# Lag of the output projection in the attention block's software pipeline, with the matching adjustments to the last head's overlap with the next layer norm

A Trainium2 kernel in raw Bass, reviewed for correctness before it was run.

## The reference

~~~python
import numpy as np
import jax
import jax.numpy as jnp
def _softmax(x, axis=-1):
    return jax.nn.softmax(x, axis=axis)
def _gelu(x):
    return jax.nn.gelu(x, approximate=True)
def _silu(x):
    return jax.nn.silu(x)
def _sigmoid(x):
    return jax.nn.sigmoid(x)
def _layernorm(x, axis=-1, eps=1e-05):
    m = jnp.mean(x, axis=axis, keepdims=True)
    v = jnp.var(x, axis=axis, keepdims=True)
    return (x - m) / jnp.sqrt(v + eps)
def _scatter_add(tgt, idx, src, axis=0):
    return tgt.at[idx].add(src)
def _segment_sum(src, seg, n):
    return jax.ops.segment_sum(src, seg, n)
kernel_name = 'mk_macaron_d2_jaxref_r8_6a3c23'
def setup_inputs(seed: int=0):
    np.random.seed(seed)
    _w = jnp.asarray
    def _L0_attn_setup():
        import jax, jax.numpy as jnp
        import numpy as np
        Q_DIM = 512
        N_HEADS = 32
        HEAD_DIM = 128
        INNER = N_HEADS * HEAD_DIM
        EPS = 1e-06
        def rms_norm(x, w):
            xf = x.astype(jnp.float32)
            var = jnp.mean(xf * xf, axis=-1, keepdims=True)
            return (w.astype(jnp.float32) * xf * jax.lax.rsqrt(var + EPS)).astype(x.dtype)
        key = jax.random.key(seed)
        ks = jax.random.split(key, 12)
        s = 1.0 / np.sqrt(Q_DIM)
        return {'hidden_states': jax.random.normal(ks[0], (2, 256, Q_DIM), dtype=jnp.float32), 'Wq': jax.random.normal(ks[1], (Q_DIM, INNER), dtype=jnp.float32) * s, 'bq': jnp.zeros((INNER,), dtype=jnp.float32), 'Wk': jax.random.normal(ks[2], (Q_DIM, INNER), dtype=jnp.float32) * s, 'bk': jnp.zeros((INNER,), dtype=jnp.float32), 'Wv': jax.random.normal(ks[3], (Q_DIM, INNER), dtype=jnp.float32) * s, 'bv': jnp.zeros((INNER,), dtype=jnp.float32), 'Wo': jax.random.normal(ks[4], (INNER, Q_DIM), dtype=jnp.float32) * s, 'bo': jnp.zeros((Q_DIM,), dtype=jnp.float32), 'gq': jnp.ones((INNER,), dtype=jnp.float32), 'gk': jnp.ones((INNER,), dtype=jnp.float32)}
    _L0_attn_in = _L0_attn_setup()
    def _L0_ffn_setup():
        import jax, jax.numpy as jnp
        import numpy as np
        M = 512
        K = 512
        def _make_2to4_mask(key, shape):
            scores = jax.random.normal(key, shape)
            g = scores.reshape(shape[0], shape[1] // 4, 4)
            rank = jnp.argsort(jnp.argsort(-jnp.abs(g), axis=-1), axis=-1)
            return (rank < 2).reshape(shape).astype(jnp.float32)
        key = jax.random.key(seed)
        k_x, k_w12, k_b12, k_w3, k_b3, k_m = jax.random.split(key, 6)
        x = jax.random.normal(k_x, (4, 256, K), dtype=jnp.float32)
        w12_dense = jax.random.normal(k_w12, (2 * M, K), dtype=jnp.float32) * (1.0 / np.sqrt(K))
        mask12 = _make_2to4_mask(k_m, (2 * M, K))
        w12 = w12_dense * mask12
        b12 = jax.random.normal(k_b12, (2 * M,), dtype=jnp.float32) * 0.01
        w3 = jax.random.normal(k_w3, (M, M), dtype=jnp.float32) * (1.0 / np.sqrt(M))
        b3 = jax.random.normal(k_b3, (M,), dtype=jnp.float32) * 0.01
        return {'x': x, 'w12': w12, 'b12': b12, 'w3': w3, 'b3': b3}
    _L0_ffn_in = _L0_ffn_setup()
    def _L1_attn_setup():
        import jax, jax.numpy as jnp
        import numpy as np
        B, S, HID = (2, 512, 512)
        H, HKV, D = (32, 8, 128)
        G = H // HKV
        EPS = 1e-06
        def _reference_tuple_inner(hidden_states, Wq, bq, Wk, bk, Wv, bv, Wo, M, z):
            b, s, _ = hidden_states.shape
            q = (hidden_states @ Wq.T + bq).reshape(b, s, H, D)
            k = (hidden_states @ Wk.T + bk).reshape(b, s, HKV, D)
            v = (hidden_states @ Wv.T + bv).reshape(b, s, HKV, D)
            sig_q = jax.nn.elu(q) + 1.0
            sig_k = jax.nn.elu(k) + 1.0
            q_sel = sig_q[:, :, ::G, :]
            num = jnp.einsum('bshd,hde->bshe', q_sel, M)
            den = jnp.einsum('bshd,hd->bsh', q_sel, z)[..., None] + EPS
            retrieved = num / den
            out_heads = jnp.repeat(retrieved, G, axis=2)
            output = out_heads.reshape(b, s, H * D) @ Wo.T
            M_new = M + jnp.einsum('bshd,bshe->hde', sig_k, v)
            z_new = z + sig_k.sum(axis=(0, 1))
            return (output, M_new, z_new)
        key = jax.random.key(seed)
        ks = jax.random.split(key, 10)
        s = 0.02
        return {'hidden_states': jax.random.normal(ks[0], (B, S, HID), jnp.float32), 'Wq': jax.random.normal(ks[1], (H * D, HID), jnp.float32) * s, 'bq': jnp.zeros((H * D,), jnp.float32), 'Wk': jax.random.normal(ks[2], (HKV * D, HID), jnp.float32) * s, 'bk': jnp.zeros((HKV * D,), jnp.float32), 'Wv': jax.random.normal(ks[3], (HKV * D, HID), jnp.float32) * s, 'bv': jnp.zeros((HKV * D,), jnp.float32), 'Wo': jax.random.normal(ks[4], (HID, H * D), jnp.float32) * s, 'M': jax.random.normal(ks[5], (HKV, D, D), jnp.float32), 'z': jax.random.uniform(ks[6], (HKV, D), jnp.float32) * 100.0 + 1.0}
    _L1_attn_in = _L1_attn_setup()
    def _L1_ffn_setup():
        import jax, jax.numpy as jnp
        import numpy as np
        HIDDEN = 512
        INTER = 1376
        def _ternary_quantize(w):
            scale = jnp.mean(jnp.abs(w))
            return jnp.clip(jnp.round(w / scale), -1.0, 1.0) * scale
        key = jax.random.key(seed)
        kx, kg, ku, kd = jax.random.split(key, 4)
        x = jax.random.normal(kx, (2, 256, HIDDEN), dtype=jnp.float32)
        w_gate = _ternary_quantize(jax.random.normal(kg, (INTER, HIDDEN), dtype=jnp.float32) * 0.02)
        w_up = _ternary_quantize(jax.random.normal(ku, (INTER, HIDDEN), dtype=jnp.float32) * 0.02)
        w_down = _ternary_quantize(jax.random.normal(kd, (HIDDEN, INTER), dtype=jnp.float32) * 0.02)
        return {'x': x, 'w_gate': w_gate, 'w_up': w_up, 'w_down': w_down}
    _L1_ffn_in = _L1_ffn_setup()
    _d = {'L0_attn_hidden_states': _L0_attn_in['hidden_states'], 'L0_attn_Wq': _L0_attn_in['Wq'], 'L0_attn_bq': _L0_attn_in['bq'], 'L0_attn_Wk': _L0_attn_in['Wk'], 'L0_attn_bk': _L0_attn_in['bk'], 'L0_attn_Wv': _L0_attn_in['Wv'], 'L0_attn_bv': _L0_attn_in['bv'], 'L0_attn_Wo': _L0_attn_in['Wo'], 'L0_attn_bo': _L0_attn_in['bo'], 'L0_attn_gq': _L0_attn_in['gq'], 'L0_attn_gk': _L0_attn_in['gk'], 'L0_ffn_w12': _L0_ffn_in['w12'], 'L0_ffn_b12': _L0_ffn_in['b12'], 'L0_ffn_w3': _L0_ffn_in['w3'], 'L0_ffn_b3': _L0_ffn_in['b3'], 'L1_attn_Wq': _L1_attn_in['Wq'], 'L1_attn_bq': _L1_attn_in['bq'], 'L1_attn_Wk': _L1_attn_in['Wk'], 'L1_attn_bk': _L1_attn_in['bk'], 'L1_attn_Wv': _L1_attn_in['Wv'], 'L1_attn_bv': _L1_attn_in['bv'], 'L1_attn_Wo': _L1_attn_in['Wo'], 'L1_attn_M': _L1_attn_in['M'], 'L1_attn_z': _L1_attn_in['z'], 'L1_ffn_w_gate': _L1_ffn_in['w_gate'], 'L1_ffn_w_up': _L1_ffn_in['w_up'], 'L1_ffn_w_down': _L1_ffn_in['w_down']}
    _x0 = _d['L0_attn_hidden_states']
    _d['L0_attn_hidden_states'] = jax.random.normal(jax.random.fold_in(jax.random.key(seed), 1), (1, 1024, 512), dtype=_x0.dtype)
    del _x0
    return _d
def reference(L0_attn_hidden_states, L0_attn_Wq, L0_attn_bq, L0_attn_Wk, L0_attn_bk, L0_attn_Wv, L0_attn_bv, L0_attn_Wo, L0_attn_bo, L0_attn_gq, L0_attn_gk, L0_ffn_w12, L0_ffn_b12, L0_ffn_w3, L0_ffn_b3, L1_attn_Wq, L1_attn_bq, L1_attn_Wk, L1_attn_bk, L1_attn_Wv, L1_attn_bv, L1_attn_Wo, L1_attn_M, L1_attn_z, L1_ffn_w_gate, L1_ffn_w_up, L1_ffn_w_down):
    def _L0_attn_ref(hidden_states, Wq, bq, Wk, bk, Wv, bv, Wo, bo, gq, gk):
        import jax, jax.numpy as jnp
        import numpy as np
        Q_DIM = 512
        N_HEADS = 32
        HEAD_DIM = 128
        INNER = N_HEADS * HEAD_DIM
        EPS = 1e-06
        def rms_norm(x, w):
            xf = x.astype(jnp.float32)
            var = jnp.mean(xf * xf, axis=-1, keepdims=True)
            return (w.astype(jnp.float32) * xf * jax.lax.rsqrt(var + EPS)).astype(x.dtype)
        B, S, _ = hidden_states.shape
        q = hidden_states @ Wq + bq
        k = hidden_states @ Wk + bk
        v = hidden_states @ Wv + bv
        q = rms_norm(q, gq)
        k = rms_norm(k, gk)
        q = q.reshape(B, S, N_HEADS, HEAD_DIM).transpose(0, 2, 1, 3)
        k = k.reshape(B, S, N_HEADS, HEAD_DIM).transpose(0, 2, 1, 3)
        v = v.reshape(B, S, N_HEADS, HEAD_DIM).transpose(0, 2, 1, 3)
        scale = 1.0 / np.sqrt(HEAD_DIM)
        attn = jnp.einsum('bhqd,bhkd->bhqk', q.astype(jnp.float32), k.astype(jnp.float32)) * scale
        attn = jax.nn.softmax(attn, axis=-1)
        out = jnp.einsum('bhqk,bhkd->bhqd', attn, v.astype(jnp.float32))
        out = out.transpose(0, 2, 1, 3).reshape(B, S, INNER).astype(hidden_states.dtype)
        return out @ Wo + bo
    def _L0_ffn_ref(x, w12, b12, w3, b3):
        import jax, jax.numpy as jnp
        import numpy as np
        M = 512
        K = 512
        def _make_2to4_mask(key, shape):
            scores = jax.random.normal(key, shape)
            g = scores.reshape(shape[0], shape[1] // 4, 4)
            rank = jnp.argsort(jnp.argsort(-jnp.abs(g), axis=-1), axis=-1)
            return (rank < 2).reshape(shape).astype(jnp.float32)
        x12 = jnp.einsum('bsk,mk->bsm', x, w12) + b12
        x1, x2 = jnp.split(x12, 2, axis=-1)
        x4 = jax.nn.silu(x1) * x2
        return jnp.einsum('bsm,nm->bsn', x4, w3) + b3
    def _L1_attn_ref(hidden_states, Wq, bq, Wk, bk, Wv, bv, Wo, M, z):
        import jax, jax.numpy as jnp
        import numpy as np
        B, S, HID = (2, 512, 512)
        H, HKV, D = (32, 8, 128)
        G = H // HKV
        EPS = 1e-06
        def _reference_tuple_inner(hidden_states, Wq, bq, Wk, bk, Wv, bv, Wo, M, z):
            b, s, _ = hidden_states.shape
            q = (hidden_states @ Wq.T + bq).reshape(b, s, H, D)
            k = (hidden_states @ Wk.T + bk).reshape(b, s, HKV, D)
            v = (hidden_states @ Wv.T + bv).reshape(b, s, HKV, D)
            sig_q = jax.nn.elu(q) + 1.0
            sig_k = jax.nn.elu(k) + 1.0
            q_sel = sig_q[:, :, ::G, :]
            num = jnp.einsum('bshd,hde->bshe', q_sel, M)
            den = jnp.einsum('bshd,hd->bsh', q_sel, z)[..., None] + EPS
            retrieved = num / den
            out_heads = jnp.repeat(retrieved, G, axis=2)
            output = out_heads.reshape(b, s, H * D) @ Wo.T
            M_new = M + jnp.einsum('bshd,bshe->hde', sig_k, v)
            z_new = z + sig_k.sum(axis=(0, 1))
            return (output, M_new, z_new)
        return _reference_tuple_inner(hidden_states, Wq, bq, Wk, bk, Wv, bv, Wo, M, z)[0]
    def _L1_ffn_ref(x, w_gate, w_up, w_down):
        import jax, jax.numpy as jnp
        import numpy as np
        HIDDEN = 512
        INTER = 1376
        def _ternary_quantize(w):
            scale = jnp.mean(jnp.abs(w))
            return jnp.clip(jnp.round(w / scale), -1.0, 1.0) * scale
        xf = x.astype(jnp.float32) / 128.0
        gate = jnp.einsum('bsh,ih->bsi', xf, w_gate)
        up = jnp.einsum('bsh,ih->bsi', xf, w_up)
        inter = jax.nn.silu(gate) * up
        inter_q = jnp.trunc(jnp.clip(inter * 128.0, -128.0, 127.0)).astype(jnp.int8)
        down = jnp.einsum('bsi,hi->bsh', inter_q.astype(jnp.float32), w_down)
        out = jnp.trunc(jnp.clip(down * 128.0, -128.0, 127.0)).astype(jnp.int8)
        return out
    x = L0_attn_hidden_states
    x = x + 0.5 * _L0_ffn_ref(_layernorm(x, axis=-1), L0_ffn_w12, L0_ffn_b12, L0_ffn_w3, L0_ffn_b3)
    x = x + _L0_attn_ref(_layernorm(x, axis=-1), L0_attn_Wq, L0_attn_bq, L0_attn_Wk, L0_attn_bk, L0_attn_Wv, L0_attn_bv, L0_attn_Wo, L0_attn_bo, L0_attn_gq, L0_attn_gk)
    x = x + 0.5 * _L0_ffn_ref(_layernorm(x, axis=-1), L0_ffn_w12, L0_ffn_b12, L0_ffn_w3, L0_ffn_b3)
    x = x + 0.5 * _L1_ffn_ref(_layernorm(x, axis=-1), L1_ffn_w_gate, L1_ffn_w_up, L1_ffn_w_down)
    x = x + _L1_attn_ref(_layernorm(x, axis=-1), L1_attn_Wq, L1_attn_bq, L1_attn_Wk, L1_attn_bk, L1_attn_Wv, L1_attn_bv, L1_attn_Wo, L1_attn_M, L1_attn_z)
    x = x + 0.5 * _L1_ffn_ref(_layernorm(x, axis=-1), L1_ffn_w_gate, L1_ffn_w_up, L1_ffn_w_down)
    return x
_drawn_inputs = setup_inputs
def setup_inputs(seed=0):
    import zlib
    import numpy as np
    out = dict(_drawn_inputs(seed))
    spreads = {'L0_attn_bq': (0.0, 0.424),
     'L0_attn_bk': (0.0, 0.8),
     'L0_attn_bv': (0.0, 0.1),
     'L0_attn_bo': (0.0, 0.1),
     'L0_attn_gq': (1.0, 0.584),
     'L0_attn_gk': (1.0, 0.582),
     'L1_attn_bq': (0.0, 2.0),
     'L1_attn_bk': (0.0, 0.1),
     'L1_attn_bv': (0.0, 0.1)}
    factors = {'L0_ffn_b12': 8.0,
     'L0_ffn_b3': 3.872,
     'L1_attn_Wq': 188.672,
     'L1_attn_Wo': 64.0,
     'L1_attn_M': 64.0,
     'L1_attn_z': 200.0}
    for name, (base, spread) in spreads.items():
        noise = np.random.default_rng([zlib.crc32(name.encode()), seed]).standard_normal(out[name].shape)
        drawn = base * np.exp(spread * noise) if base else spread * noise
        out[name] = jnp.asarray(drawn.astype(out[name].dtype))
    for name, factor in factors.items():
        out[name] = (out[name] * factor).astype(out[name].dtype)
    return out
~~~

## The kernel before

This version passed the check below.

Parts that the change does not touch are left out, as marked.

~~~python
from contextlib import ExitStack
import concourse.bass as bass
from concourse import mybir
F32 = mybir.dt.float32
F32R = mybir.dt.float32r
ALU = mybir.AluOpType
ACT = mybir.ActivationFunctionType
AX = mybir.AxisListType
P = 128
TOK = 1024
DM = 512
NT = TOK // P
KB = DM // P
HALF = 512
NH = TOK // HALF
CHUNK = 1024
FIRST = CHUNK // DM
FFN1_BANK = 2
AHEAD = 2
LN_EPS = 1e-5
RMS_EPS = 1e-6
HEADS = 32
HD = 128
INNER = HEADS * HD
GROUP = HALF // HD
NGROUPS = HEADS // GROUP
M0 = 512
MB0 = M0 // P
INTER = 1376
IB = (INTER + P - 1) // P
QSCALE = 128.0
ROUND = float(2 ** 23)
KVH = 8
REP = HEADS // KVH
MZ = HD + 2
HEADW = KB * HD + MZ
RET_EPS = 1e-6
LINE = 64
# ... lines 39 to 44 left out
class Core:
    def __init__(self, nc, ctx):
# ... lines 47 to 49 left out
        self.cols_in = ctx.enter_context(nc.semaphore("cols_in"))
        self.tail_stored = ctx.enter_context(nc.semaphore("tail_stored"))
        self.x = ctx.enter_context(nc.sbuf_tensor("x", [P, NT, DM], F32))
        self.ident = ctx.enter_context(nc.sbuf_tensor("ident", [P, P], F32))
# ... lines 54 to 56 left out
        self.second_raw = ctx.enter_context(nc.sbuf_tensor("second_raw", [P, CHUNK], F32))
        self.ps = [ctx.enter_context(nc.psum_tensor(f"ps{i}", [P, 2 * HALF], F32)) for i in range(4)]
    def open_attention(self, ctx):
        nc = self.nc
        self.rk = ctx.enter_context(nc.sbuf_tensor("rk", [P, TOK], F32))
        self.keys0 = ctx.enter_context(nc.sbuf_tensor("keys0", [P, 2, TOK], F32))
        self.k_raw, self.kn = (self.keys0[:, i, :] for i in range(2))
        self.queries0 = ctx.enter_context(nc.sbuf_tensor("queries0", [P, 2, TOK], F32R))
        self.q0 = tuple(self.queries0[:, i, :] for i in range(2))
        self.v_res = [ctx.enter_context(nc.sbuf_tensor(f"v_res{i}", [P, HALF], F32)) for i in range(2)]
        cols = ctx.enter_context(nc.sbuf_tensor("cols", [P, whole(4 * HEADS + NT + 3 * GROUP)], F32))
        self.cols = {n: cols[:, i * HEADS:(i + 1) * HEADS] for i, n in enumerate(("bq", "bk", "gq", "gk"))}
        self.rq = cols[:, 4 * HEADS:4 * HEADS + NT]
        self.acc = ctx.enter_context(nc.sbuf_tensor("acc", [P, 2, TOK], F32))
        small = ctx.enter_context(nc.sbuf_tensor("softmax", [P, whole(3 * 4 + 2 * NT)], F32))
# ... lines 72 to 75 left out
    def semaphore(self, name):
        s = self.sem_ctx.enter_context(self.nc.semaphore(name))
# ... lines 78 to 97 left out
class Chunk:
    def __init__(self, nc, ctx, name, n=CHUNK, raw=None, pad=0, joined=False):
        self.raw = raw or ctx.enter_context(nc.sbuf_tensor(f"{name}_raw", [P, n], F32))
        if joined:
            self.both = ctx.enter_context(nc.sbuf_tensor(f"{name}_parts", [P, 2 * n], F32R))
            self.hi, self.lo = self.both[:, 0:n], self.both[:, n:2 * n]
            return
        self.hi = ctx.enter_context(nc.sbuf_tensor(f"{name}_hi", [P, max(n, pad)], F32R))
        self.lo = ctx.enter_context(nc.sbuf_tensor(f"{name}_lo", [P, n], F32R))
    def parts(self, c, n=P):
        return self.hi[:, c:c + n], self.lo[:, c:c + n]
class Prefetch:
    early = False
    def __init__(self, core, ctx, tag, following):
# ... lines 112 to 115 left out
        self.s_second = core.semaphore(f"{tag}_second_in")
        self.s_in, self.s_hi, self.s_lo = (core.semaphore(f"{tag}_first_{n}") for n in ("in", "hi", "lo"))
# ... lines 118 to 126 left out
    def load(self, sp):
        self.load_first(sp)
        if self.second is not None:
            self.load_second(sp)
        if self.third is not None:
            self.load_third(sp)
    def high(self, act):
# ... lines 134 to 140 left out
class ValueWeights:
    def __init__(self, core, ctx):
        self.nc = core.nc
        self.raw = ctx.enter_context(self.nc.sbuf_tensor("wv_raw", [P, KB, HALF], F32))
        self.raw_halves = [self.raw[:, 2 * i:2 * i + 2, :] for i in range(2)]
        self.hi, self.lo = (ctx.enter_context(self.nc.sbuf_tensor(f"wv_{n}", [P, KB, HALF], F32R))
                            for n in ("hi", "lo"))
        self.xT = [core.keys0, core.acc]
class ValuePrefetch:
    early = True
    def __init__(self, core, tag, weights, src):
        self.nc, self.weights, self.src = core.nc, weights, src
        self.s_in, self.s_hi, self.s_lo = (core.semaphore(f"{tag}_wv_{n}") for n in ("in", "hi", "lo"))
# ... lines 154 to 162 left out
class LayerNormBuffers:
    def __init__(self, nc, ctx):
        def sb(name, shape, dt=F32):
            return ctx.enter_context(nc.sbuf_tensor(f"ln_{name}", shape, dt))
# ... lines 167 to 175 left out
class LayerNorm:
    STEPS = NT + 3
    def __init__(self, core, ctx, tag, banks, prefetch, ahead, ahead_at=NT, keep=None, sign=1.0):
# ... lines 179 to 183 left out
        def sem(name):
            return core.semaphore(f"{tag}_ln_{name}")
# ... lines 186 to 247 left out
    def scalar(self, act, k):
        self.high(act, k)
        self.root(act, k)
        if self.keep is not None:
            for t in [k - 4] if k < self.STEPS - 1 else [NT - 2, NT - 1]:
                if t >= 0:
# ... lines 254 to 287 left out
    def transposed(self, pe, t):
        pe.wait_ge(self.s_xn, t + 1)
        wait(pe, self.s_lo if self.keep is None else self.s_kept, t + 1 - len(self.banks))
        for b in range(KB):
            last = self.nc.tensor.transpose(self._psum(t)[:, b, :], self.xn[:, t % 2, b * P:(b + 1) * P],
# ... lines 293 to 315 left out
def product(nc, out, pairs, start=True, stop=True, more=False):
    terms = []
    for (sh, sl), (mh, ml) in pairs:
        terms.append((sh, mh))
        if ml is not None:
            terms.append((sh, ml))
        if sl is not None:
            terms.append((sl, mh))
    for n, (s, m) in enumerate(terms):
# ... lines 325 to 327 left out
def setup_block(core, ins, following, ahead):
    nc, ln = core.nc, core.ln
    SIZE = NT // NH
    with ExitStack() as ctx:
        loaded = [core.semaphore(f"setup_loaded{t}") for t in range(NT)]
        made = core.semaphore("setup_made")
        s_stats, s_aggr, s_var, s_sd, s_r0, s_corr, s_rstd = (
            core.semaphore(f"setup_{n}_done") for n in ("stats", "aggr", "var", "sd", "r0", "corr", "rstd"))
        s_xn, s_T, s_hi, s_lo = (core.semaphore(f"setup_{n}") for n in ("xn_done", "transposed", "hi_done", "lo_done"))
        prefetch = Prefetch(core, ctx, "setup", following)
        xn = ctx.enter_context(nc.sbuf_tensor("setup_xn", [P, NT, DM], F32))
# ... lines 339 to 443 left out
def ffn0_block(core, ins, tag, following, ahead, weights=None):
    nc = core.nc
    x, xT = core.x, core.ln
    with ExitStack() as ctx:
        def sb(name, shape, dt=F32):
            return ctx.enter_context(nc.sbuf_tensor(f"{tag}_{name}", shape, dt))
        def sem(name):
            return core.semaphore(f"{tag}_{name}")
# ... lines 452 to 598 left out
def qkv_block(core, ins, scratch, values):
    nc = core.nc
    with ExitStack() as ctx:
        def sb(name, shape, dt=F32):
            return ctx.enter_context(nc.sbuf_tensor(f"qkv_{name}", shape, dt))
        def sem(name):
            return core.semaphore(f"qkv_{name}")
        QUADS, UNITS, EARLY, WITHIN, BODY = 4, 8, 5, 1, 6
        A11, A12, S1, S2, S3, A22, S4 = range(7)
        C11, C22, C21, C12 = range(4)
        PART = 2 * HD
        AT_SUMS, AT_SPREAD = 2, 4
        VALUE_PARTS = {0: (0, 1), 2: (2, 3)}
        LAST = NGROUPS * QUADS
# ... lines 613 to 699 left out
        A_BANK, SUMS_BANK = core.bank(4), core.bank(2)
# ... lines 701 to 1146 left out
                times(d_bank(j), j, S4, B22, more=True).then_inc(p3_done, 1)
            def second(g, j):
                wait(pe, c_done[C11], g * QUADS + j)
                times(A_BANK, j, A12, B21).then_inc(p2_done, 1)
            def values_unit(g, u):
                s = slice(u * P, (u + 1) * P)
                if u < BODY:
                    wait(pe, v_lo_done, g * KB)
                if not is_first(g) or u >= EARLY:
                    wait(pe, v_res_done, g * UNITS + u - (1 if u < 2 else 2))
                product(nc, values_bank(g, u), [
                    ((xT.hi[:, k, s], xT.lo[:, k, s]), (values.hi[:, k, :], values.lo[:, k, :])) for k in range(KB)])\
                    .then_inc(v_done, FIRST + 1 if is_first(g) and u == FIRST else 1)
            def sums():
                pe.wait_ge(acc_done, LAST * 4)
                for a in range(2):
                    for t in range(NT):
                        last = nc.tensor.matmul(SUMS_BANK[:, a * NT + t:a * NT + t + 1],
                                                acc[a][:, t * P:(t + 1) * P], ones[:, 0:1], start=True, stop=True)
                last.then_inc(sums_done, 1)
            def first_scores():
                pe.wait_ge(q_in, 32)
                pe.wait_ge(k0_lo_done, 1)
                for t in range(AHEAD):
                    s = slice(t * P, (t + 1) * P)
                    for n in range(NH):
                        m = slice(n * HALF, (n + 1) * HALF)
                        last = product(nc, core.ps[t][:, m], [((core.q0[0][:, s], core.q0[1][:, s]),
                                                               (core.first.hi[:, m], core.first.lo[:, m]))])
                    last.then_inc(scores_done, 1)
            def spread():
                pe.wait_ge(diag_done, 1)
                for th in range(NH):
                    last = nc.tensor.matmul(core.bank(th), ones[:], diag[:, 4 * th:4 * th + 4, :],
                                            start=True, stop=True)
                last.then_inc(spread_done, 1)
            for u in range(FIRST, EARLY - WITHIN):
                values_unit(0, u)
            def body(g):
                for j in range(QUADS):
                    c = g * QUADS + j
                    pe.wait_ge(blocks_lo, c + 1)
                    wait(pe, c_done[C21], c - 1)
                    times(e_bank(j), j, A11, B11).then_inc(p1_done, 1)
                    second(g, j)
                    if j > 0:
                        if is_first(g) and j == 1:
                            pe.wait_ge(t_lo_done, 4)
                        fourth(g, j - 1)
                    elif not is_first(g):
                        values_unit(g - 1, BODY)
                    else:
                        for u in range(EARLY - WITHIN, EARLY):
                            values_unit(0, u)
                        pe.wait_ge(t_lo_done, 2)
                    pe.wait_ge(early_lo, c + 1)
                    pe.wait_ge(p1_kept, c + 1)
                    times(e_bank(j), j, S2, T2, more=True).then_inc(p6_done, 1)
                    if j > 0:
                        third(g, j - 1)
                    wait(pe, c_done[C12], c - 1)
                    if is_first(g) and j < FIRST:
                        pe.wait_ge(v_res_done, j + 1)
                    times(d_bank(j), j, S1, T1).then_inc(p5_done, 1)
                    if j == 0 and not is_first(g):
                        values_unit(g - 1, BODY + 1)
                    if is_first(g) and j == 0:
                        pe.wait_ge(t_lo_done, 3)
                    pe.wait_ge(u2_kept, c + 1)
                    times(e_bank(j), j, S3, T3, more=True).then_inc(p7_done, 1)
                for u in tail_units(g):
                    values_unit(g, u)
                    if u == tail_units(g)[0]:
                        fourth(g, QUADS - 1)
                        third(g, QUADS - 1)
                    if is_last(g) and u == AT_SUMS:
                        sums()
                    if is_last(g) and u == AT_SPREAD:
                        spread()
                    if is_last(g) and u == UNITS - 2:
                        first_scores()
            groups(pe, body)
def attention_block(core, ins, scratch, following, ahead):
    nc = core.nc
    x = core.x
    T_LAG, PV_LAG, OUT_LAG, WO_LAG = 2, 6, 10, 11
    FIRST_V, FIRST_K = 3, 5
    Y_AT = NT // NH + OUT_LAG - WO_LAG
    BODY = 2 * NT
    STEPS = HEADS * NT
    with ExitStack() as ctx:
        def sb(name, shape, dt=F32):
            return ctx.enter_context(nc.sbuf_tensor(f"at_{name}", shape, dt))
        def sem(name):
            return core.semaphore(f"at_{name}")
        def pair(name, shape):
            return [(sb(f"{name}{i}_hi", shape, F32R), sb(f"{name}{i}_lo", shape, F32R)) for i in range(2)]
        k_raw, v_raw = core.k_raw, sb("v_raw", [P, NT, HD])
        o_raw = sb("o_raw", [P, DM])
        kn = core.kn
        k2 = [(core.ln.hi[:, 2 * i, :], core.ln.hi[:, 2 * i + 1, :]) for i in range(2)]
        q2 = [tuple(part[:] for part in core.q0), (core.ln.lo[:, 0, :], core.ln.lo[:, 1, :])]
        v2 = [tuple(core.ln.lo[:, k, :].rearrange("p (t d) -> p t d", d=HD) for k in (2, 3)),
              tuple(sb(n, [P, NT, HD], F32R)[:] for n in ("v_hi", "v_lo"))]
        o2 = pair("o", [P, DM])
        pT2 = pair("pT", [P, NT, HALF])
        y2 = pair("y", [P, HALF])
        probs = [core.acc[:, i, :] for i in range(2)] + [sb(f"probs{i}", [P, TOK])[:] for i in range(2, 4)]
        maxes, nbias, sums, rsums = core.maxes, core.nbias, core.sums, core.rsums
        k_in, v_in, o_in = (sem(f"{n}_in") for n in ("k", "v", "o"))
        q_in = [sem(f"q{i}_in") for i in range(2)]
        kn_done = sem("kn_done")
        k_hi, k_lo, v_hi, v_lo, o_hi, o_lo = (
            sem(f"{n}_done") for n in ("k_hi", "k_lo", "v_hi", "v_lo", "o_hi", "o_lo"))
        s_scores, s_max, s_bias, s_exp, s_rsum = (
            sem(n) for n in ("scores_done", "max_done", "bias_done", "exp_done", "rsum_done"))
        s_T, s_pT_hi, s_pT_lo = sem("transposed"), sem("pT_hi_done"), sem("pT_lo_done")
        s_pv, s_y_hi, s_y_lo = sem("pv_done"), sem("y_hi_done"), sem("y_lo_done")
        s_wo, s_added = sem("wo_done"), sem("added")
        last_var, last_corr, last_rstd = (sem(n) for n in ("last_var_done", "last_corr_done", "last_rstd_done"))
        prefetch = Prefetch(core, ctx, "at", following)
        ln = LayerNorm(core, ctx, "at", (2, 3, 4, 5), prefetch, ahead, sign=-1.0)
        block = core.open_block(ctx)
        rk, rq = core.rk[:], core.rq
        T_BANKS, PV_BANK, WO_BANK = core.ps[2], 6, 7
        def scores(l):
            return core.ps[l % 2]
        def steps(eng, step):
            for l in range(BODY):
                step(0, l)
            with eng.Fori(1, STEPS // BODY - 1) as i:
                for l in range(BODY):
                    step(i, l)
            for l in range(BODY):
                step(STEPS // BODY - 1, l)
            for l in range(WO_LAG):
                step(STEPS // BODY, l)
        def exists(i, l, lag=0):
            return not isinstance(i, int) or 0 <= BODY * i + l - lag < STEPS
        def made_ahead(i, l):
            return isinstance(i, int) and i == 0 and l < AHEAD
        def count(i, l):
            return AHEAD + 1 if isinstance(i, int) and i == 0 and l == AHEAD else 1
        def last_heads(i):
            return isinstance(i, int) and i == STEPS // BODY - 1
        def final(i, l):
            k = BODY * i + l - WO_LAG - (HEADS - 1) * NT if isinstance(i, int) else -1
            return k if k >= 0 else None
        def lagging(i, l, lag):
            m = (l - lag) % BODY
            return (BODY // 4 * i + (l - lag) // 4), (m // 4) % 2, m // NT, m % 4
        def next_head(i, l):
            h = 2 * i + l // NT + 1
            return h, (l // NT + 1) % 2, not isinstance(h, int) or h < HEADS
        @block.sync
        def _(sp):
            def load(dst, src, h, arrived):
                sp.dma_start(dst, src[bass.ds(h, 1)].rearrange("a p n -> p (a n)")).then_inc(arrived, 16)
            def head(h, hp):
                if not isinstance(h, int) or h >= 1:
                    wait(sp, kn_done, h - 1)
                    load(k_raw[:], scratch["k"], h, k_in)
                    wait(sp, s_scores, (h - 1) * NT)
                    for part, n in zip(q2[hp], ("q_hi", "q_lo")):
                        load(part.bitcast(F32), scratch[n], h, q_in[hp])
                wait(sp, v_lo, h)
                wait(sp, v_hi, h)
                load(v_raw[:].rearrange("p t d -> p (t d)"), scratch["v_flat"], h, v_in)
                wait(sp, o_lo, h)
                wait(sp, o_hi, h)
                load(o_raw[:], ins["Wo"], h, o_in)
            head(0, 0)
            sp.wait_ge(core.tail_stored, 2 * 16)
            head(1, 1)
            with sp.Fori(1, HEADS // 2) as i:
                for hp in range(2):
                    head(2 * i + hp, hp)
            prefetch.load(sp)
        @block.gpsimd
        def _(pool):
            def part_lo(dst, a, b, done, count, arrived):
                pool.wait_ge(arrived, count)
                nc.gpsimd.tensor_tensor(dst, a, b, ALU.subtract).then_inc(done, 1)
            def k_norm(h):
                pool.wait_ge(k_in, h * 16)
                wait(pool, k_hi, h - 1)
                nc.gpsimd.tensor_tensor(kn[:], k_raw[:], rk, ALU.mult).then_inc(kn_done, 1)
            def k_part(h, hp):
                part_lo(k2[hp][1], kn[:], k2[hp][0], k_lo, h, k_hi)
            def v_part(h, hp):
                part_lo(v2[hp][1], v_raw[:], v2[hp][0], v_lo, h + 1, v_hi)
            def step(i, l):
                h, hp, there = next_head(i, l)
                if l % NT == 0 and there:
                    k_norm(h)
                if l % NT == 1 and there:
                    k_part(h, hp)
                if l % NT == 7 and there:
                    v_part(h, hp)
                if l == 0 and isinstance(i, int) and i == 0:
                    v_part(0, 0)
                if l % NT == 5 and exists(i, l):
                    hh, par = 2 * i + l // NT, l // NT
                    part_lo(o2[par][1][:], o_raw[:], o2[par][0][:], o_lo, hh + 1, o_hi)
                if last_heads(i) and l == 12:
                    prefetch.low(pool, nc.gpsimd)
                if final(i, l) is not None:
                    ln.newton(pool, final(i, l))
                    if final(i, l) < NT - 1:
                        ln.variance(pool, final(i, l))
            steps(pool, step)
        @block.scalar
        def _(act):
            def k_split(h, hp):
                wait(act, kn_done, h)
                wait(act, s_scores, (h - 1) * NT)
                nc.scalar.activation(k2[hp][0], kn[:], ACT.Copy).then_inc(k_hi, 1)
            def v_part(h, hp):
                act.wait_ge(v_in, (h + 1) * 16)
                wait(act, s_pv, 2 * h - 2)
                nc.scalar.activation(v2[hp][0], v_raw[:], ACT.Copy).then_inc(v_hi, 1)
            def y_high(i, l):
                J, jp, _, _ = lagging(i, l, OUT_LAG)
                act.wait_ge(s_pv, J + 1)
                wait(act, s_wo, 4 * (J - 1))
                nc.scalar.activation(y2[jp][0][:], core.bank(PV_BANK), ACT.Copy).then_inc(s_y_hi, 1)
            def step(i, l):
                p = BODY * i + l
                if l % 4 == OUT_LAG % 4 and exists(i, l, OUT_LAG) and final(i, l) is None:
                    y_high(i, l)
                if final(i, l) == Y_AT - 1:
                    y_high(i, l + 1)
                if exists(i, l, T_LAG):
                    q = p - T_LAG
                    J, jp, _, w = lagging(i, l, T_LAG)
                    for b in range(2):
                        act.wait_ge(s_T, 2 * q + b + 1)
                        if w == 0 and b == 0:
                            wait(act, s_pv, J - 1)
                        nc.scalar.activation(
                            pT2[jp][0][:, 4 * b:4 * b + 4, w * P:(w + 1) * P],
                            T_BANKS[:, b * HALF:(b + 1) * HALF].rearrange("p (k n) -> p k n", k=4),
                            ACT.Copy).then_inc(s_pT_hi, 1)
                if exists(i, l) and not made_ahead(i, l):
                    act.wait_ge(s_bias, p + 1)
                    wait(act, s_T, 2 * (p - 4) + 2)
                    nc.scalar.activation(probs[l % 4], scores(l)[:], ACT.Exp, bias=nbias[:, l % 4:l % 4 + 1],
                                         scale=rq[:, l % NT:l % NT + 1], accum_out=sums[:, l % 4:l % 4 + 1])\
                        .then_inc(s_exp, count(i, l))
                h, hp, there = next_head(i, l)
                first = isinstance(i, int) and i == 0
                if l == FIRST_V and first:
                    v_part(0, 0)
                if l == (FIRST_K if first and l < NT else l // NT * NT + 1) and there:
                    k_split(h, hp)
                if l % NT == 7 and there:
                    v_part(h, hp)
                if l % NT == 5 and exists(i, l):
                    hh, par = 2 * i + l // NT, l // NT
                    act.wait_ge(o_in, (hh + 1) * 16)
                    wait(act, s_wo, (hh - 1) * NT)
                    nc.scalar.activation(o2[par][0][:], o_raw[:], ACT.Copy).then_inc(o_hi, 1)
                if last_heads(i) and l == 12:
                    prefetch.high(act)
                k = final(i, l)
                if k is not None:
                    last_head(k)
            def last_head(k):
                if k == Y_AT - 1:
                    ln.root(act, k)
                if k >= 1:
                    ln.high(act, k + 1)
                    ln.scaled(act, k - 1)
                if k < NT - 1:
                    if k != Y_AT - 1:
                        ln.root(act, k)
                    ln.centred(act, k)
            steps(act, step)
            act.wait_ge(last_var, 1)
            nc.scalar.activation(ln.sd[:, NT - 1:NT], ln.var[:, NT - 1:NT], ACT.Sqrt).then_inc(ln.s_sd, 1)
            ln.centred(act, NT - 1)
            ln.high(act, NT + 1)
            ln.scaled(act, NT - 1, last_rstd, 1)
            ln.high(act, NT + 2)
            nc.scalar.preload_act_table(ACT.Sigmoid)
        @block.vector
        def _(v):
            def step(i, l):
                p = BODY * i + l
                if l % 4 == OUT_LAG % 4 and exists(i, l, OUT_LAG):
                    J, jp, _, _ = lagging(i, l, OUT_LAG)
                    v.wait_ge(s_y_hi, J + 1)
                    nc.vector.tensor_tensor(y2[jp][1][:], core.bank(PV_BANK), y2[jp][0][:], ALU.subtract)\
                        .then_inc(s_y_lo, 1)
                if exists(i, l) and not made_ahead(i, l):
                    v.wait_ge(s_scores, p + 1)
                    nc.vector.reduce_max(maxes[:, l % 4:l % 4 + 1], scores(l)[:], AX.X).then_inc(s_max, count(i, l))
                    v.wait_ge(s_max, p + 1)
                    nc.vector.tensor_scalar(nbias[:, l % 4:l % 4 + 1], maxes[:, l % 4:l % 4 + 1],
                                            rq[:, l % NT:l % NT + 1], -1.0, ALU.mult, ALU.mult)\
                        .then_inc(s_bias, count(i, l))
                if exists(i, l, T_LAG):
                    q = p - T_LAG
                    _, jp, _, w = lagging(i, l, T_LAG)
                    for b in range(2):
                        v.wait_ge(s_pT_hi, 2 * q + b + 1)
                        out = (slice(None), slice(4 * b, 4 * b + 4), slice(w * P, (w + 1) * P))
                        nc.vector.tensor_tensor(
                            pT2[jp][1][out], T_BANKS[:, b * HALF:(b + 1) * HALF].rearrange("p (k n) -> p k n", k=4),
                            pT2[jp][0][out], ALU.subtract).then_inc(s_pT_lo, 1)
                if exists(i, l):
                    if not made_ahead(i, l):
                        v.wait_ge(s_exp, p + 1)
                    nc.vector.reciprocal(rsums[:, l:l + 1], sums[:, l % 4:l % 4 + 1]).then_inc(s_rsum, 1)
                if exists(i, l, WO_LAG):
                    _, jp, _, w = lagging(i, l, WO_LAG)
                    tile, c = jp * 4 + w, (l - WO_LAG) % BODY
                    v.wait_ge(s_wo, p - WO_LAG + 1)
                    v.wait_ge(s_rsum, p - WO_LAG + 1)
                    wait(v, s_added, p - WO_LAG)
                    nc.vector.scalar_tensor_tensor(out=x[:, tile, :], in0=core.bank(WO_BANK), scalar=rsums[:, c:c + 1],
                                                   in1=x[:, tile, :], op0=ALU.mult, op1=ALU.add)\
                        .then_inc(s_added, 1)
                    if final(i, l) is not None:
                        v.wait_ge(s_added, STEPS - NT + final(i, l) + 1)
                        ln.vector_first(v, final(i, l))
                        ln.moments(v, final(i, l))
                        if Y_AT <= final(i, l):
                            ln.low(v, final(i, l) - 3)
            def last_factor():
                c = slice(NT - 1, NT)
                v.wait_ge(ln.s_aggr, NT)
                nc.vector.tensor_scalar(ln.var[:, c], ln.meanvar[:, c, 1], LN_EPS, None, ALU.add)\
                    .then_inc(last_var, 1)
                ln.low(v, NT - 3)
                ln.vector_first(v, NT)
                v.wait_ge(ln.s_r0, NT)
                nc.vector.tensor_tensor(ln.corr[:, c], ln.var[:, c], ln.r0[:, c], ALU.mult).then_inc(last_corr, 1)
                v.wait_ge(last_corr, 1)
                nc.vector.scalar_tensor_tensor(out=ln.corr[:, c], in0=ln.corr[:, c], scalar=0.5, in1=ln.r0[:, c],
                                               op0=ALU.mult, op1=ALU.mult).then_inc(last_corr, 1)
                v.wait_ge(last_corr, 2)
                nc.vector.scalar_tensor_tensor(out=ln.rstd[:, c], in0=ln.corr[:, c], scalar=-1.5, in1=ln.r0[:, c],
                                               op0=ALU.add, op1=ALU.mult).then_inc(last_rstd, 1)
            steps(v, step)
            last_factor()
            for t in (NT - 2, NT - 1):
                ln.low(v, t)
        @block.tensor
        def _(pe):
            def step(i, l):
                p = BODY * i + l
                if exists(i, l) and not made_ahead(i, l):
                    qt, hp = l % NT, l // NT
                    (qh, ql), (kh, kl) = q2[hp], k2[hp]
                    if isinstance(i, int) and 2 * i + hp == 0:
                        kh, kl = core.first.hi, core.first.lo
                    elif qt == 0:
                        pe.wait_ge(k_hi, 2 * i + hp)
                        pe.wait_ge(k_lo, 2 * i + hp)
                    if qt == 0:
                        wait(pe, q_in[hp], 32 * (i + hp))
                    if not made_ahead(i, l - 2):
                        wait(pe, s_exp, p - 1)
                    s = slice(qt * P, (qt + 1) * P)
                    for n in range(NH):
                        m = slice(n * HALF, (n + 1) * HALF)
                        last = product(nc, scores(l)[:, m], [((qh[:, s], ql[:, s]), (kh[:, m], kl[:, m]))])
                    last.then_inc(s_scores, count(i, l))
                if exists(i, l, T_LAG):
                    q = p - T_LAG
                    if not made_ahead(i, l - T_LAG):
                        pe.wait_ge(s_exp, q + 1)
                    for b in range(2):
                        wait(pe, s_pT_lo, 2 * (q - 1) + b + 1)
                        for k in range(4 * b, 4 * b + 4):
                            last = nc.tensor.transpose(T_BANKS[:, k * P:(k + 1) * P],
                                                       probs[(l - T_LAG) % 4][:, k * P:(k + 1) * P], core.ident[:])
                        last.then_inc(s_T, 1)
                if exists(i, l, WO_LAG):
                    J, jp, hp, w = lagging(i, l, WO_LAG)
                    if w == 0:
                        pe.wait_ge(s_y_lo, J + 1)
                        if jp == 0:
                            pe.wait_ge(o_lo, 2 * i + (l - WO_LAG) // NT + 1)
                    wait(pe, s_added, p - WO_LAG)
                    s = slice(w * P, (w + 1) * P)
                    product(nc, core.bank(WO_BANK), [((y2[jp][0][:, s], y2[jp][1][:, s]),
                                                      (o2[hp][0][:], o2[hp][1][:]))]).then_inc(s_wo, 1)
                if exists(i, l, PV_LAG):
                    J, jp, hp, c = lagging(i, l, PV_LAG)
                    if c == 0:
                        pe.wait_ge(s_pT_lo, 8 * J + 8)
                        wait(pe, s_y_lo, J)
                        if jp == 0:
                            pe.wait_ge(v_lo, 2 * i + (l - PV_LAG) // NT + 1)
                    terms = []
                    for k in (2 * c, 2 * c + 1):
                        (vh, vl), (ph, pl) = v2[hp], pT2[jp]
                        terms += [(vh, ph, k), (vh, pl, k), (vl, ph, k)]
                    for n, (a, b, k) in enumerate(terms):
                        last = nc.tensor.matmul(core.bank(PV_BANK), a[:, k, :], b[:, k, :], start=(c == 0 and n == 0),
                                                stop=(c == 3 and n == len(terms) - 1))
                    if c == 3:
                        last.then_inc(s_pv, 1)
                k = final(i, l)
                if k is not None and k >= 2:
                    pe.wait_ge(s_exp, STEPS)
                    ln.transposed(pe, k - 2)
            steps(pe, step)
            ln.first_part(pe, 0, 0, KB)
            ln.transposed(pe, NT - 2)
            ln.first_part(pe, 1, 0, KB // 2)
            ln.transposed(pe, NT - 1)
            ln.first_part(pe, 1, KB // 2, KB)
class Truncation:
    def __init__(self, core, ctx, tag):
        self.nc = nc = core.nc
        def sb(name):
            return ctx.enter_context(nc.sbuf_tensor(f"{tag}_{name}", [P, 2, HALF], F32))
        def sem(name):
            return core.semaphore(f"{tag}_{name}")
# ... lines 1569 to 1603 left out
def ffn1_block(core, ins, tag, following=None, ahead=None, out=None):
    nc = core.nc
    x, xT = core.x, core.ln
    with ExitStack() as ctx:
        def sb(name, shape, dt=F32):
            return ctx.enter_context(nc.sbuf_tensor(f"{tag}_{name}", shape, dt))
        def sem(name):
            return core.semaphore(f"{tag}_{name}")
        prefetch = Prefetch(core, ctx, tag, following) if out is None else None
        ln = LayerNorm(core, ctx, tag, (4, 5, 2, 3), prefetch, ahead, sign=-1.0) if out is None else None
        tr = Truncation(core, ctx, tag)
        w = [core.first, Chunk(nc, ctx, f"{tag}_w", raw=core.second_raw)]
# ... lines 1616 to 1631 left out
        UP_UNITS = IB * NH
        def up_bank(n, part):
            return core.bank((FFN1_BANK + 2 * n) % 6 + part)
        LAST = NT - 1
# ... lines 1636 to 1640 left out
        def _(sp):
            for b in range(IB):
# ... lines 1643 to 1646 left out
                sp.dma_start(wd[b % 2][:], ins["wdT"][b]).then_inc(wd_in[b % 2], 16)
            if out is None:
                sp.dma_start(core.ln.spare[:, 0:KVH], ins["bq1T"]).then_inc(bq_in, 16)
                sp.wait_ge(up_done, UP_UNITS - 1)
# ... lines 1651 to 1668 left out
        def _(act):
# ... lines 1670 to 1673 left out
            for n in range(UP_UNITS + 1):
# ... lines 1675 to 1685 left out
                if n >= 1:
                    tr.magnitude(act, n - 1)
            if out is None:
                prefetch.high(act)
                nc.scalar.preload_act_table(ACT.Sqrt)
# ... lines 1691 to 1825 left out
def retrieval_block(core, ins, following, ahead):
    nc = core.nc
    x, xT = core.x, core.ln
    with ExitStack() as ctx:
        def sb(name, shape, dt=F32):
            return ctx.enter_context(nc.sbuf_tensor(f"rt_{name}", shape, dt))
        def sem(name):
            return core.semaphore(f"rt_{name}")
        prefetch = Prefetch(core, ctx, "rt", following)
        ln = LayerNorm(core, ctx, "rt", (6, 7), prefetch, ahead)
        RING = 3
        TH = NT // NH
        raws = [core.first.raw, core.second_raw]
        w = [core.first, Chunk(nc, ctx, "rt_w1", whole(HEADW), raw=raws[1])]
        WO_RING = 3
# ... lines 1841 to 1863 left out
        UNITS = KVH * NH
        LAG = 2
# ... lines 1866 to 2056 left out
def macaron(nc, ins, out):
    scratch = {n: nc.dram_tensor(f"scratch_{n}", [HEADS, P, TOK], F32).ap() for n in ("k", "q_hi", "q_lo")}
    v = nc.dram_tensor("scratch_v", [HEADS, P, NT, HD], F32).ap()
# ... lines 2060 to 2076 left out
def kernel(**inputs):
# ... lines 2078 to 2113 left out
    ins = {n: nc.dram_tensor(f"in_{n}", v.shape, mybir.dt.from_np(v.dtype), kind="ExternalInput").ap()
           for n, v in arrays.items()}
    out = nc.dram_tensor("out_x", (TOK, DM), F32, kind="ExternalOutput").ap()
# ... lines 2117 to 2120 left out
~~~

## The change

The attention block runs scores, transposes, probabilities times V, and the Wo projection as one software pipeline with fixed lags in steps. The change issues the Wo projection and the residual add one step sooner, in the same step as the split of the PV result into high and low parts. This shortens the pipeline's tail by one step. The conditions that place the last PV split and the layer norm's low parts in the final steps are rewritten to fit the new numbering.

~~~diff
--- before.py
+++ after.py
@@ -1228,9 +1228,9 @@
             groups(pe, body)
 def attention_block(core, ins, scratch, following, ahead):
     nc = core.nc
     x = core.x
-    T_LAG, PV_LAG, OUT_LAG, WO_LAG = 2, 6, 10, 11
+    T_LAG, PV_LAG, OUT_LAG, WO_LAG = 2, 6, 10, 10
     FIRST_V, FIRST_K = 3, 5
     Y_AT = NT // NH + OUT_LAG - WO_LAG
     BODY = 2 * NT
     STEPS = HEADS * NT
@@ -1371,9 +1371,9 @@
                 wait(act, s_wo, 4 * (J - 1))
                 nc.scalar.activation(y2[jp][0][:], core.bank(PV_BANK), ACT.Copy).then_inc(s_y_hi, 1)
             def step(i, l):
                 p = BODY * i + l
-                if l % 4 == OUT_LAG % 4 and exists(i, l, OUT_LAG) and final(i, l) is None:
+                if l % 4 == OUT_LAG % 4 and exists(i, l, OUT_LAG) and final(i, l) != Y_AT:
                     y_high(i, l)
                 if final(i, l) == Y_AT - 1:
                     y_high(i, l + 1)
                 if exists(i, l, T_LAG):
@@ -1470,9 +1470,9 @@
                     if final(i, l) is not None:
                         v.wait_ge(s_added, STEPS - NT + final(i, l) + 1)
                         ln.vector_first(v, final(i, l))
                         ln.moments(v, final(i, l))
-                        if Y_AT <= final(i, l):
+                        if final(i, l) >= 3:
                             ln.low(v, final(i, l) - 3)
             def last_factor():
                 c = slice(NT - 1, NT)
                 v.wait_ge(ln.s_aggr, NT)
~~~

## The check

The check is the build for the chip, then a run in the instruction-level simulator with its race detector on. The run must end, and the outputs must be finite and agree with the reference within bounds. The ways it can end:

A. it passes
B. a data race: two accesses to the same memory (SBUF, PSUM or DRAM) that nothing orders, a PSUM bank conflict among them
C. a semaphore race: a wait that different increments can meet, or an increment or clear that is not ordered with a wait and can change what the wait sees
D. deadlock or hang: instructions wait on each other for ever, whether the build finds the cycle, the simulator stops, or the run times out
E. NaN or inf turns up in an output or on the way
F. wrong values: finite, but they differ from the reference by more than the check allows
G. a read of memory that was never written or still holds another tile's data, or an access out of bounds
H. the build refuses the kernel: no space, an operand or instruction that the hardware rules do not allow, or a check of the builder such as low-precision accumulation
I. the chip stops the program with an error

## The review, before the run

**Final indices.** `final` is now p − 258. The tail `for l in range(WO_LAG)` runs p = 256..265, so k runs 0..7 at l = 2..9. The longest lag gives p − 10 = 255 at p = 265, so every projection still runs. PV ends at p = 261 and the transposes at p = 257.

**Count of `y_high`.** The last two groups are J = 62 at p = 258 (k = 0) and J = 63 at p = 262 (k = 4). `Y_AT` is 4 + 10 − 10 = 4.
- The old guard `final(i, l) is None` would have dropped J = 62. The new guard `!= Y_AT` keeps it and skips only J = 63.
- J = 63 is issued at k = 3 by `y_high(i, l + 1)`, where `lagging(16, 6, 10)` gives 63.
- `s_y_hi` therefore reaches 64 with no double. The vector engine splits at l = 2 and l = 6, also 64 in all.

**Steady-state cycle (least trusted place).** At p = 4J+10, PE's projection waits `s_y_lo` J+1 in the same step that makes it.
- Vector does that split first in step p, after `s_y_hi` J+1.
- Scalar does `y_high` first in step p, after `s_pv` J+1.
- PE raised that in step p−1, since PV with c = 3 is at 4J+9.
- The ends of step p−1 on Scalar and Vector need only PE work up to step p−1.
- Scalar's later waits on `s_T` in step p are met by transposes that PE issues before the projection.

There is no cycle, only less slack.

**Tail cycle.**
- PE at k = 3 does WO 3, PV c = 3, then `transposed(1)`, so `s_pv` 64 precedes the layer-norm wait.
- Scalar at k = 3 does `y_high(63)`, `root(3)`, `high(4)`, `scaled(2)`, `centred(3)`.
- `root(3)` needs moments of tile 3. Those need WO 3 and apparently `root(2)`, both earlier.
- Vector at k = 4 splits J = 63, PE then does WO 4, and `transposed(2)` needs `scaled(2)`, done at k = 3.

The layer-norm bodies are hidden, but their calls keep the same order in k except for `root`, which is hoisted at k = 3 instead of k = 2.

**`ln.low`.** `final(i, l) >= 3` yields tiles 0..4, exactly as the old `Y_AT` = 3 did. `last_factor` adds 5 and the closing loop adds 6 and 7. `transposed(4)` and `transposed(5)` need `s_lo` 1 and 2, which come at k = 3 and k = 4, before PE's k = 6 and k = 7.

**PSUM.** The Trainium skill's PSUM page says that two engines in one bank and quadrant at once is an error, so each bank was checked.
- Bank 6: the next PV waits `s_y_lo`, which follows both readers.
- Bank 7: each projection waits `s_added` p − 10, the previous add.
- Banks 2–5 for the layer norm: `s_exp` 256 frees the score banks. PV at p = 258 has already waited `s_pT_lo` 512, before `transposed(0)` at p = 260.

**`y2`, `o2`, `rsums`.**
- `wait(act, s_wo, 4 * (J - 1))` covers the group two back in the same slot.
- `o2` is refilled at step 8h+5, after head h−2's last projection at 8h+1. Its own first use is at 8h+10.
- `rsums` column l is read 10 steps after its write and overwritten after 16. The read waits `s_rsum` p − 9.

**Aliases on `core.ln`.** The layer norm writes hi and lo over `k2`, `q2[1]` and `v2[0]`. Head 30 is the last user of `v2[0]`, ending at p = 253. Head 31's PV, still running at k = 3, reads `v_hi` and `v_lo`, which are separate buffers. Head 31's scores end at p = 255.

**`xn` slots.** `centred(k)` follows `high(k+1)`, which should wait for the transpose of tile k−2, the previous owner of that slot. Hoisting `root` does not change this.

**Indices with a loop register.** At l = 2 the projection's head is 2i − 1 and J is 4i − 2, and the tile comes from (l − 10) mod 16. The `o_lo` wait is 2i. At i = 0 projections start at l = 10, with J = 0.

**Residual add.** `s_added` is awaited at 248 + k + 1, which equals p − 9. Layer-norm statistics of a tile therefore start after its final add.

**Numerics and build.** Operands, order of sums and allocations do not change, and the program is one step shorter.

A 0.91, B 0.03, C 0.01, D 0.03, E 0.003, F 0.01, G 0.003, H 0.003, I 0.001

Forecast: A.

## The result

The version passed the check. It also gave the right result on a Trainium2 chip.

## An earlier try

An earlier version of this change deadlocked:

~~~text
DeadlockException: Deadlock detected!
simulate(): machine quiescent with 20 timeline(s) still parked — deadlock:
  core 0 I-4224: parked on SemWait { wait: SyncWait { sync_type: semaphore, id: 123, ant_name: Some("at_ln_aggr_done"), wait_mode: sem_ge_imm, wait_value: Some(1), wait_reg: None }, receive_overhead_ns: 35 }
  core 0 I-4226: parked on DeviceAcquire { device: Engine { engine: Pool, component: WAIT_STAGE }, role: OTHER, parts: DeviceParts { mask: 65535, mode: 0 } }
  core 0 I-4228: parked on DeviceAcquire { device: Engine { engine: Pool, component: WAIT_STAGE }, role: OTHER, parts: DeviceParts { mask: 65535, mode: 0 } }
  core 0 I-4230: parked on DeviceAcquire { device: Engine { engine: Pool, component: WAIT_STAGE }, role: OTHER, parts: DeviceParts { mask: 65535, mode: 0 } }
  core 0 I-4232: parked on DeviceAcquire { device: Engine { engine: Pool, component: WAIT_STAGE }, role: OTHER, parts: DeviceParts { mask: 65535, mode: 0 } }
  core 0 I-4234: parked on DeviceAcquire { device: Engine { engine: Pool, component: WAIT_STAGE }, role: OTHER, parts: DeviceParts { mask: 65535, mode: 0 } }
[cut]
~~~

From that version to this one:

~~~diff
--- before.py
+++ after.py
@@ -1366,19 +1366,19 @@
                 wait(act, s_pv, 2 * h - 2)
                 nc.scalar.activation(v2[hp][0], v_raw[:], ACT.Copy).then_inc(v_hi, 1)
             def y_high(i, l):
                 J, jp, _, _ = lagging(i, l, OUT_LAG)
                 act.wait_ge(s_pv, J + 1)
                 wait(act, s_wo, 4 * (J - 1))
                 nc.scalar.activation(y2[jp][0][:], core.bank(PV_BANK), ACT.Copy).then_inc(s_y_hi, 1)
             def step(i, l):
                 p = BODY * i + l
-                if l % 4 == OUT_LAG % 4 and exists(i, l, OUT_LAG) and final(i, l) is None:
+                if l % 4 == OUT_LAG % 4 and exists(i, l, OUT_LAG) and final(i, l) != Y_AT:
                     y_high(i, l)
                 if final(i, l) == Y_AT - 1:
                     y_high(i, l + 1)
                 if exists(i, l, T_LAG):
                     q = p - T_LAG
                     J, jp, _, w = lagging(i, l, T_LAG)
                     for b in range(2):
                         act.wait_ge(s_T, 2 * q + b + 1)
                         if w == 0 and b == 0:
~~~

## Which parts matter

Each of these was run through the same check:

- the change without its part at lines 1232 to 1232 (from `T_LAG, PV_LAG, OUT_LAG, WO_LAG = 2, 6, 10, 11`) of the kernel before: passed the check
- the change without its part at lines 1375 to 1375 (from `if l % 4 == OUT_LAG % 4 and exists(i, l, OUT_LAG) and final(i, l) is N`) of the kernel before: deadlocked ("DeadlockException: Deadlock detected! / simulate(): machine quiescent with 20 timeline(s) still parked — deadlock: /   core 0 I-4224: parked on SemWait { wait: SyncWait { sync_type: semaphore, id: 123, ant_name: Some("at_ln_aggr_done"), wait_mode: sem_ge_imm, wait_value: Some(1), wait_reg: None }, receive_overhead_ns: 35 }")
- the change without its part at lines 1474 to 1474 (from `if Y_AT <= final(i, l):`) of the kernel before: gave wrong values ("output 0 (1, 1024, 512): relative error 7.497e-02 (under 2e-2 is asked for); farthest at (0, 108, 30): 1.31764817237854 for -0.15921035408973694")

## Why

**What had to hold.** With `WO_LAG` at 10, `final` is p − 258, where p is `BODY * i + l`. The tail `for l in range(WO_LAG)` runs p = 256 to 265, so k runs 0 to 7 and the last projection is step 255. `Y_AT` becomes 4 + 10 − 10 = 4.

**The wait that moved.** At p = 4J + 10 the projection of group J now waits `pe.wait_ge(s_y_lo, J + 1)` in the step where Vector makes that split.
- Vector's split stands first in its step. It waits `s_y_hi` J + 1, which Scalar's `y_high` raises first in its own step once `s_pv` has reached J + 1.
- PE raises that count at p = 4J + 9, one step earlier, so the chain only points back.
- In the same step PE also starts PV of group J + 1, whose `wait(pe, s_y_lo, J)` asks for the same count. Up to group 62 the projection's wait on `s_y_lo` therefore adds no new dependence there; group 63 has no next PV, and its high split is issued at k = 3, one step before its projection. It places the same wait a little earlier in PE's order.
- A lag of 9 would break it. The projection comes before PV in PE's step, so PE would wait for a split that needs its own later PV (not run).

**The high split of group 62.** It falls at p = 258, which is now k = 0. The old guard `final(i, l) is None` drops it. The new guard `final(i, l) != Y_AT` keeps it and skips only group 63 at k = 4, which k = 3 has already issued through `y_high(i, l + 1)`.

The earlier try and the run without this part both deadlocked with the same first line. In code order at p = 258:
- Vector stands at the head of its step and waits `s_y_hi` 63. Groups 0 to 61 gave 62.
- PE waits `s_y_lo` 63 in its projection block, which comes before its PV block for group 63.
- Scalar's next `y_high` is at k = 3 and needs `s_pv` 64, which comes from that PV.

So Vector waits for Scalar, Scalar for PE, and PE for Vector. Scalar may stop even before that `y_high`, at `ln.root` for tile 0, whose body is not printed. The printed wait on `at_ln_aggr_done` for 1 fits this. Vector's `ln.moments` for tile 0 comes after its stuck split, and the parked lines below that wait are queued behind Pool.

**The low parts of the layer norm.** `final(i, l) >= 3` gives `ln.low` tiles 0 to 4; tiles 5, 6 and 7 follow in `last_factor` and the closing loop. The old `Y_AT <= final(i, l)` with `Y_AT` = 4 starts at tile 1. The run with it gave a relative error of 7.497e-02, farthest at (0, 108, 30). The low part of tile 0 was never made, and token 108 lies in that tile if tokens fill the tiles in order, 128 to a tile (the load is not printed). `q2[1]` and `v2[0]` lived in `core.ln.lo` before, so stale finite values there are the likely source.

**Why all three parts belong together.** With `WO_LAG` still 11 the new guards pass. There `Y_AT` is 3, so `>= 3` is the old test. Group 62 falls before k = 0, and group 63 falls at k = 3 and is skipped as before. The guards are neutral at 11 and needed at 10.

**Buffers.**
- Bank 7 is guarded by `wait(pe, s_added, p - WO_LAG)`.
- Bank 6 is guarded by `s_y_lo`.
- The `y2` slot is guarded by `wait(act, s_wo, 4 * (J - 1))`.
- An `rsums` column is read 10 steps after its write, behind a wait on `s_rsum`, and written again after 16 by the same engine.

**Not settled.** No timing is shown, so the gain is unknown. The layer-norm bodies are left out, so the hoisted `root` at k = 3 rests on the passing run. Why the run with the old `ln.low` test ended instead of hanging, one low part short, depends in part on waits that are not printed.

## On a chip

A simulator pass fixes one set of timings, while the chip may overlap Scalar, Vector and TensorE differently on banks 6 and 7; the Trainium skill's PSUM page says such an overlap in one bank and quadrant raises an error and can return wrong data or drop writes. The printed semaphore waits order those accesses within the attention block whatever the timing, and the result states that the version was also right on a Trainium2 chip.

## The review in hindsight

The forecast was right. The deciding step was recomputing the tail with the new lag: "The old guard `final(i, l) is None` would have dropped J = 62. The new guard `!= Y_AT` keeps it and skips only J = 63." The earlier try and the run without that part show the drop is a deadlock. The `ln.low` step, "yields tiles 0..4, exactly as the old `Y_AT` = 3 did", names the other place that a run proves necessary.

The steady-state argument reached the right end by a longer road than needed. PE's PV block already waited for the same `s_y_lo` count in the same step, which shows that the earlier projection's wait on `s_y_lo` adds no new dependence up to group 62. Its waits on `s_added` and `o_lo`, and group 63 in the tail, still had to be checked as the review did. No real flaw affects the forecast.

## What to carry to other kernels

When a lag in a software pipeline changes, renumber the drain by hand and list, for each conditional in the tail, exactly which groups or tiles it issues. A guard written as "before the tail starts" or tied to a derived constant can silently drop one item: here one such drop gave a deadlock, and another left one tile's low part unmade and gave wrong values. Check that each item is issued exactly once, that the waits, followed back through each engine's order, form no cycle, and that each buffer's reuse is still ordered after its last reader.
